# A change to a kernel

A Trainium2 kernel in Tile for eight cores. Each change is traced through the code before it is run; then its result is given, and at the end why.

## The inputs

From the reference program:

~~~python
kernel_name = 'mk_adj_ffn_d2_adj_r2_7ddf5a'
~~~

The reference program's inputs, by name, type and shape, before any split over the cores:

~~~text
x: bfloat16 [3327, 256]
adj: bfloat16 [3327, 3327]
L0_gnn_weight: bfloat16 [256, 256]
L0_gnn_bias: bfloat16 [256]
L0_gnn_node_w: bfloat16 [256, 1]
L0_gnn_edge_w: bfloat16 [256, 256]
L0_ffn_Wg: bfloat16 [256, 8]
L0_ffn_bg: bfloat16 [8]
L0_ffn_W1: bfloat16 [8, 256, 512]
L0_ffn_W3: bfloat16 [8, 256, 512]
L0_ffn_W2: bfloat16 [8, 512, 256]
L1_gnn_W: bfloat16 [256, 256]
L1_gnn_b: bfloat16 [256]
L1_ffn_gate_w: bfloat16 [8, 256]
L1_ffn_w1: bfloat16 [8, 1024, 256]
L1_ffn_b1: bfloat16 [8, 1024]
L1_ffn_w2: bfloat16 [8, 256, 1024]
L1_ffn_b2: bfloat16 [8, 256]
~~~

## The kernel

This version passes the check below.

~~~python
import concourse.bass as bass
import concourse.tile as tile
from concourse import mybir
ALU = mybir.AluOpType
ACT = mybir.ActivationFunctionType
AX = mybir.AxisListType
BF = mybir.dt.bfloat16
F32 = mybir.dt.float32
N = 3327
T = 416
D = 256
R = 8
MT = [128, 128, 128, 32]
NEG = -9000000000000000.0
GROUPS = [list(range(8))]
def input_shard_spec():
    ax = ("core_a", "core_b", "hbm")
    return {
        "L1_ffn_w1": (ax, None, None),
        "L1_ffn_w2": (ax, None, None),
    }
def kernel(tc, ins, outs):
    nc = tc.nc
    out = outs[0]
    because = "rank index is below 8"
    sp_pid = nc.sync.partition_id()
    sp_start = nc.s_assert_within(nc.sync.snap(sp_pid * T), 0, 2912, skip_runtime_bounds_check_because=because)
    sp_last = nc.s_assert_within(nc.sync.snap(sp_pid * T + (T - 1) - sp_pid // 7), 415, N - 1, skip_runtime_bounds_check_because=because)
    ac_pid = nc.scalar.partition_id()
    ac_start = nc.s_assert_within(nc.scalar.snap(ac_pid * T), 0, 2912, skip_runtime_bounds_check_because=because)
    ac_last = nc.s_assert_within(nc.scalar.snap(ac_pid * T + (T - 1) - ac_pid // 7), 415, N - 1, skip_runtime_bounds_check_because=because)
    from contextlib import ExitStack
    with ExitStack() as st:
        cpool = st.enter_context(tc.sbuf_pool(name="const", bufs=1))
        wk = st.enter_context(tc.sbuf_pool(name="work", bufs=2))
        dram = st.enter_context(tc.tile_pool(name="dram", bufs=1, space=bass.MemoryType.DRAM))
        xb = cpool.tile([128, 4, D], BF, name="xb")
        nc.sync.dma_start(out=xb[:, 0:3, :], in_=ins["x"][bass.ds(sp_start, 384), :].rearrange("(g p) d -> p g d", p=128))
        nc.sync.dma_start(out=xb[:31, 3, :], in_=ins["x"][bass.ds(sp_start + 384, 31), :])
        nc.sync.dma_start(out=xb[31:32, 3, :], in_=ins["x"][bass.ds(sp_last, 1), :])
        ew = cpool.tile([128, 2, D], BF, name="ew")
        nc.scalar.dma_start(out=ew[:], in_=ins["L0_gnn_edge_w"][:].rearrange("(k p) c -> p k c", p=128))
        gw = cpool.tile([128, 2, D], BF, name="gw")
        nc.scalar.dma_start(out=gw[:], in_=ins["L0_gnn_weight"][:].rearrange("(k p) c -> p k c", p=128))
        nw = cpool.tile([128, D], BF, name="nw")
        nc.scalar.dma_start(out=nw[:], in_=ins["L0_gnn_node_w"][:].rearrange("d o -> (o d)").partition_broadcast(128))
        bias0 = cpool.tile([128, D], BF, name="bias0")
        nc.scalar.dma_start(out=bias0[:], in_=ins["L0_gnn_bias"][:].partition_broadcast(128))
        w1n = cpool.tile([128, 2, D], BF, name="w1n")
        nc.scalar.dma_start(out=w1n[:], in_=ins["L1_gnn_W"][:].rearrange("(k p) c -> p k c", p=128))
        bias1 = cpool.tile([128, D], BF, name="bias1")
        nc.scalar.dma_start(out=bias1[:], in_=ins["L1_gnn_b"][:].partition_broadcast(128))
        wg = cpool.tile([128, 2, 8], BF, name="wg")
        nc.scalar.dma_start(out=wg[:], in_=ins["L0_ffn_Wg"][:].rearrange("(k p) e -> p k e", p=128))
        bg = cpool.tile([128, 8], BF, name="bg")
        nc.scalar.dma_start(out=bg[:], in_=ins["L0_ffn_bg"][:].partition_broadcast(128))
        gwn = cpool.tile([8, D], BF, name="gwn")
        nc.scalar.dma_start(out=gwn[:], in_=ins["L1_ffn_gate_w"][:])
        b1n = cpool.tile([64, 128], BF, name="b1n")
        nc.scalar.dma_start(out=b1n[:], in_=ins["L1_ffn_b1"][:].rearrange("e (m p) -> (e m) p", p=128))
        b2n = cpool.tile([8, D], BF, name="b2n")
        nc.scalar.dma_start(out=b2n[:], in_=ins["L1_ffn_b2"][:])
        ident = cpool.tile([128, 128], BF, name="ident")
        nc.gpsimd.memset(ident[:], 1.0)
        nc.gpsimd.affine_select(ident[:], ident[:], pattern=[[-1, 128]], compare_op=ALU.is_equal, fill=0.0, base=0, channel_multiplier=1)
        identf = cpool.tile([128, 128], F32, name="identf")
        nc.gpsimd.memset(identf[:], 1.0)
        nc.gpsimd.affine_select(identf[:], identf[:], pattern=[[-1, 128]], compare_op=ALU.is_equal, fill=0.0, base=0, channel_multiplier=1)
        onesf = cpool.tile([128, 128], F32, name="onesf")
        nc.gpsimd.memset(onesf[:], 1.0)
        nhalf = cpool.tile([128, 4], F32, name="nhalf")
        nc.gpsimd.memset(nhalf[:], -0.5)
        x = cpool.tile([128, 4, D], F32, name="x")
        xn = cpool.tile([128, 4, D], BF, name="xn")
        xnT = cpool.tile([128, 2, T], BF, name="xnT")
        adjT = cpool.tile([128, 26, T], BF, name="adjT")
        w0 = cpool.tile([128, 8, 3072], BF, name="w0")
        adj_src = ins["adj"]
        def ln_stats(src):
            mv = wk.tile([128, 4, 2], F32, name="mv")
            nc.gpsimd.memset(mv[:], 1.0)
            for g in range(4):
                m = MT[g]
                s6 = wk.tile([128, 6], F32, name="s6")
                nc.vector.bn_stats(s6[:m, :], src[:m, g, :])
                nc.vector.bn_aggr(mv[:m, g, :], s6[:m, :])
            rstd = wk.tile([128, 4], F32, name="rstd")
            nc.vector.tensor_scalar_add(rstd[:], mv[:, :, 1], 1e-5)
            nc.gpsimd.tensor_tensor(rstd[:], rstd[:], nhalf[:], ALU.pow)
            return mv, rstd
        def ln_apply(dst, src, mv, rstd):
            for g in range(4):
                m = MT[g]
                nc.vector.tensor_scalar(dst[:m, g, :], src[:m, g, :], mv[:m, g, 0:1], rstd[:m, g:g + 1], ALU.subtract, ALU.mult)
        def transpose_x(psp):
            for k in range(2):
                pt = psp.tile([128, 512], BF, name="pt")
                for g in range(4):
                    m = MT[g]
                    nc.tensor.transpose(pt[:, g * 128:g * 128 + m], xn[:m, g, k * 128:(k + 1) * 128], ident[:m, :m])
                nc.vector.tensor_copy(xnT[:, k, :], pt[:, :T])
        with ExitStack() as s2:
            ap = s2.enter_context(tc.sbuf_pool(name="att", bufs=1))
            sp = s2.enter_context(tc.sbuf_pool(name="att2", bufs=2))
            psT = s2.enter_context(tc.psum_pool(name="psT", bufs=2))
            psS = s2.enter_context(tc.psum_pool(name="psS", bufs=4))
            psO = s2.enter_context(tc.psum_pool(name="psO", bufs=2))
            adj = ap.tile([128, 4, N + 1], BF, name="adj")
            nc.vector.memset(adj[:, :, N:N + 1], 0.0)
            for g in range(4):
                m = MT[g]
                eng, stt = (nc.sync, sp_start) if g % 2 == 0 else (nc.scalar, ac_start)
                if g == 3:
                    m = 31
                    eng.dma_start(out=adj[31:32, g, :N], in_=adj_src[bass.ds(ac_last, 1), :])
                eng.dma_start(out=adj[:m, g, :N], in_=adj_src[bass.ds(stt + g * 128, m), :])
            wn = sp.tile([128, 4096], BF, name="wn", tag="S")
            nc.sync.dma_start(out=wn[:, 0:2048].rearrange("p (m d) -> p m d", m=8), in_=ins["L1_ffn_w1"][:].rearrange("o (m p) d -> p (o m) d", p=128))
            nc.scalar.dma_start(out=wn[:, 2048:4096].rearrange("p (k h) -> p k h", k=2), in_=ins["L1_ffn_w2"][:].rearrange("o (k p) h -> p (o k) h", p=128))
            mv, rstd = ln_stats(xb)
            xnf = sp.tile([128, 4, D], F32, name="xnf", tag="P")
            ln_apply(xnf, xb, mv, rstd)
            for g in range(4):
                m = MT[g]
                nc.vector.tensor_copy(xn[:m, g, :], xnf[:m, g, :])
                nc.vector.tensor_tensor(x[:m, g, :], xb[:m, g, :], bias0[:m, :], ALU.add)
            nl = ap.tile([128, 4], F32, name="nl")
            nc.gpsimd.memset(nl[:], -1e30)
            for g in range(4):
                m = MT[g]
                junk = wk.tile([128, D], F32, name="junk", bufs=1)
                nc.vector.scalar_tensor_tensor(junk[:m, :], xnf[:m, g, :], 1.0, nw[:m, :], ALU.mult, ALU.mult, accum_out=nl[:m, g:g + 1])
            transpose_x(psT)
            snd = ap.tile([128, 1600], BF, name="snd")
            srem = ap.tile([32, D], BF, name="srem")
            for c in range(2):
                ps = psS.tile([128, 512], F32, name="ps")
                for k in range(2):
                    nc.tensor.matmul(ps[:, :T], ew[:, k, c * 128:(c + 1) * 128], xnT[:, k, :], start=(k == 0), stop=(k == 1))
                nc.scalar.copy(snd[:, c * T:(c + 1) * T], ps[:, :T])
            for g in range(4):
                m = MT[g]
                ps = psS.tile([128, 512], F32, name="ps")
                for k in range(2):
                    nc.tensor.matmul(ps[:m, :D], xnT[:, k, g * 128:g * 128 + m], gw[:, k, :], start=(k == 0), stop=(k == 1))
                if g < 3:
                    nc.scalar.copy(snd[:, 832 + g * D:832 + (g + 1) * D], ps[:, :D])
                else:
                    nc.scalar.copy(srem[:, :], ps[:32, :D])
            g1 = ap.tile([128, R, 1600], BF, name="g1")
            g1r = ap.tile([128, 2, D], BF, name="g1r")
            g1n = ap.tile([128, R, 4], F32, name="g1n")
            with tc.collective(replica_groups=GROUPS, shared_outs=[g1[:], g1r[:], g1n[:]], sems=1) as cc:
                (recv,) = cc.sems
                tot = 0
                tot += cc.remote_dma_broadcast_einops(g1n[:], nl[:], remote_sem=recv, repeat="R p f -> S p R f")
                tot += cc.remote_dma_broadcast_einops(g1[:], snd[:], remote_sem=recv, repeat="R p f -> S p R f")
                for h in range(2):
                    tot += cc.remote_dma_broadcast_einops(g1r[:, h, :], srem[16 * h:16 * h + 16, :], remote_sem=recv, repeat="R p f -> S (R p) f")
                cc.wait_inc(recv, tot, acquire=[g1[:], g1r[:], g1n[:]])
            for e in range(8):
                nc.vector.tensor_copy(w0[:, e, 0:1], g1r[:, 0, 0:1])
                nc.vector.tensor_copy(w0[:, e, 1024:1025], g1r[:, 0, 0:1])
                nc.vector.tensor_copy(w0[:, e, 2048:2049], g1r[:, 0, 0:1])
                eng = nc.sync if e % 2 == 0 else nc.scalar
                eng.dma_start(out=w0[:, e, 0:1024].rearrange("p (k h) -> p k h", k=2), in_=ins["L0_ffn_W1"][e].rearrange("(k p) h -> p k h", p=128))
                eng.dma_start(out=w0[:, e, 1024:2048].rearrange("p (k h) -> p k h", k=2), in_=ins["L0_ffn_W3"][e].rearrange("(k p) h -> p k h", p=128))
                eng.dma_start(out=w0[:, e, 2048:3072].rearrange("p (m d) -> p m d", m=4), in_=ins["L0_ffn_W2"][e].rearrange("(m p) d -> p m d", p=128))
            def rem_cols(eng, src_ap, m):
                t = wk.tile([128, 256], BF, name="remt", bufs=6)
                sv = src_ap.rearrange("p (r k) -> p r k", k=T)
                for h in range(2):
                    eng.tensor_copy(t[:m, h * 128:(h + 1) * 128].rearrange("p (r k) -> p r k", k=16), sv[:, :, 384 + 16 * h:400 + 16 * h])
                return t
            def tr_cols(dst, src_ap, m, j, rem):
                if j < 24:
                    r, g = divmod(j, 3)
                    c0 = T * r + g * 128
                    v = src_ap[:, c0:c0 + 128]
                else:
                    v = rem[:m, (j - 24) * 128:(j - 23) * 128]
                nc.tensor.transpose(dst, v, ident[:m, :m])
            arem = [rem_cols(nc.gpsimd, adj[:MT[g], g, :], MT[g]) for g in range(4)]
            for j in range(26):
                pt = psT.tile([128, 512], BF, name="pt")
                for g in range(4):
                    m = MT[g]
                    tr_cols(pt[:, g * 128:g * 128 + m], adj[:m, g, :], m, j, arem[g])
                nc.scalar.copy(adjT[:, j, :], pt[:, :T])
            for g in range(4):
                m = MT[g]
                nc.vector.tensor_scalar(adj[:m, g, :N], adj[:m, g, :N], 0.0, NEG, ALU.is_le, ALU.mult)
            wl = cpool.tile([128, 4096], BF, name="wl")
            for k in range(2):
                for q in range(2):
                    pt = psT.tile([128, 512], BF, name="pt")
                    for mm in range(4):
                        m = q * 4 + mm
                        nc.tensor.transpose(pt[:, mm * 128:(mm + 1) * 128], wn[:, m * 256 + k * 128:m * 256 + k * 128 + 128], ident[:])
                    nc.scalar.copy(wl[:, k * 1024 + q * 512:k * 1024 + (q + 1) * 512], pt[:])
            for q in range(4):
                pt = psT.tile([128, 512], BF, name="pt")
                for mm in range(2):
                    for k in range(2):
                        m = q * 2 + mm
                        nc.tensor.transpose(pt[:, (mm * 2 + k) * 128:(mm * 2 + k + 1) * 128], wn[:, 2048 + k * 1024 + m * 128:2048 + k * 1024 + m * 128 + 128], ident[:])
                nc.scalar.copy(wl[:, 2048 + q * 512:2048 + (q + 1) * 512], pt[:])
            na = ap.tile([128, 4], F32, name="na")
            nc.gpsimd.affine_select(g1n[:, 7, 3:4], g1n[:, 7, 3:4], pattern=[[0, 1]], compare_op=ALU.not_equal, fill=-1e30, base=-31, channel_multiplier=1)
            pm = wk.tile([128, 1], F32, name="pm")
            nc.vector.reduce_max(pm[:], g1n[:].rearrange("p r g -> p (r g)"), axis=AX.X)
            ps = psO.tile([128, 512], F32, name="po")
            nc.tensor.transpose(ps[:1, :128], pm[:], identf[:])
            gm = wk.tile([1, 1], F32, name="gm")
            nc.vector.reduce_max(gm[:], ps[:1, :128], axis=AX.X)
            ps = psO.tile([128, 512], F32, name="po")
            nc.tensor.matmul(ps[:, :1], onesf[:1, :], gm[:], start=True, stop=True)
            ngm = wk.tile([128, 1], F32, name="ngm")
            nc.vector.tensor_scalar_mul(ngm[:], ps[:, :1], -1.0)
            ex = wk.tile([128, 32], F32, name="ex")
            exs = wk.tile([128, 1], F32, name="exs")
            nc.scalar.activation(ex[:], g1n[:].rearrange("p r g -> p (r g)"), ACT.Exp, bias=ngm[:], accum_out=exs[:])
            ps = psO.tile([128, 512], F32, name="po")
            nc.tensor.matmul(ps[:, :1], onesf[:], exs[:], start=True, stop=True)
            rs = wk.tile([128, 1], F32, name="rs")
            nc.vector.reciprocal(rs[:], ps[:, :1])
            nc.scalar.activation(na[:], nl[:], ACT.Exp, bias=ngm[:])
            nc.vector.tensor_scalar(na[:], na[:], rs[:], None, ALU.mult)
            for g in range(4):
                m = MT[g]
                S = sp.tile([128, N], F32, name="S", tag="S")
                mx = wk.tile([128, R], F32, name="mx")
                for r in range(R):
                    c0 = T * r
                    n = T - 1 if r == 7 else T
                    ps = psS.tile([128, 512], F32, name="ps")
                    for c in range(2):
                        nc.tensor.matmul(ps[:m, :n], snd[:, c * T + g * 128:c * T + g * 128 + m], g1[:, r, c * T:c * T + n], start=(c == 0), stop=(c == 1))
                    nc.vector.tensor_tensor_reduce(S[:m, c0:c0 + n], ps[:m, :n], adj[:m, g, c0:c0 + n], 1.0, -3e38, ALU.add, ALU.max, mx[:m, r:r + 1])
                nm = wk.tile([128, 1], F32, name="nm")
                nc.vector.tensor_reduce(nm[:m], mx[:m, :], AX.X, ALU.max, negate=True)
                P = sp.tile([128, N + 1], BF, name="P", tag="P")
                nc.gpsimd.memset(P[:m, N:N + 1], 0.0)
                sm = wk.tile([128, 1], F32, name="sm")
                nc.scalar.activation(P[:m, :N], S[:m, :], ACT.Exp, bias=nm[:m], accum_out=sm[:m])
                prem = rem_cols(nc.vector, P[:m, :], m)
                AT = sp.tile([128, 26, 128], BF, name="AT", bufs=1)
                for q in range(7):
                    js = list(range(q * 4, min(26, q * 4 + 4)))
                    pt = psT.tile([128, 512], BF, name="pt")
                    ptv = pt[:].rearrange("p (j i) -> p j i", i=128)
                    for i, j in enumerate(js):
                        tr_cols(ptv[:, i, :m], P[:m, :], m, j, prem)
                    nc.vector.tensor_tensor(AT[:, js[0]:js[-1] + 1, :m], ptv[:, :len(js), :m], adjT[:, js[0]:js[-1] + 1, g * 128:g * 128 + m], ALU.mult)
                po = psO.tile([128, 512], F32, name="po")
                for j in range(26):
                    if j < 24:
                        r, gg = divmod(j, 3)
                        rhs = g1[:, r, 832 + gg * D:832 + (gg + 1) * D]
                    else:
                        rhs = g1r[:, j - 24, :]
                    nc.tensor.matmul(po[:m, :D], AT[:, j, :m], rhs, start=(j == 0), stop=(j == 25))
                sc = wk.tile([128, 1], F32, name="sc")
                nc.vector.reciprocal(sc[:m], sm[:m])
                nc.vector.tensor_tensor(sc[:m], sc[:m], na[:m, g:g + 1], ALU.mult)
                nc.vector.scalar_tensor_tensor(x[:m, g, :], po[:m, :D], sc[:m], x[:m, g, :], ALU.mult, ALU.add)
        fp = st.enter_context(tc.sbuf_pool(name="ffn", bufs=2))
        psT = st.enter_context(tc.psum_pool(name="psT2", bufs=2))
        psH = st.enter_context(tc.psum_pool(name="psH", bufs=4))
        psY = st.enter_context(tc.psum_pool(name="psY", bufs=2))
        w1p = st.enter_context(tc.sbuf_pool(name="w1p", bufs=1))
        wL = w1p.tile([128, R, 4096], BF, name="wL")
        with tc.collective(replica_groups=GROUPS, shared_outs=[wL[:]], sems=1) as cc:
            (recv,) = cc.sems
            tot = cc.remote_dma_broadcast_einops(wL[:], wl[:], remote_sem=recv, repeat="R p f -> S p R f")
            cc.wait_inc(recv, tot, acquire=[wL[:]])
        w1T = cpool.tile([128, 2, D], BF, name="w1T")
        for k in range(2):
            pt = psT.tile([128, 512], BF, name="pt")
            for k2 in range(2):
                nc.tensor.transpose(pt[:, k2 * 128:(k2 + 1) * 128], w1n[:, k2, k * 128:(k + 1) * 128], ident[:])
            nc.vector.tensor_copy(w1T[:, k, :], pt[:, :D])
        gT1 = cpool.tile([128, 2, 8], BF, name="gT1")
        pt = psT.tile([128, 512], BF, name="pt")
        for k in range(2):
            nc.tensor.transpose(pt[:, k * 8:(k + 1) * 8], gwn[:, k * 128:(k + 1) * 128], ident[:8, :8])
        nc.vector.tensor_copy(gT1[:].rearrange("p k e -> p (k e)"), pt[:, :16])
        b1T = cpool.tile([128, 64], F32, name="b1T")
        pt = psT.tile([128, 512], BF, name="pt")
        nc.tensor.transpose(pt[:, :64], b1n[:], ident[:64, :64])
        nc.vector.tensor_copy(b1T[:], pt[:, :64])
        def gates(wgt, bgt):
            gt = wk.tile([128, 4, 8], F32, name="gt")
            for g in range(4):
                m = MT[g]
                ps = psY.tile([128, 512], F32, name="py")
                for k in range(2):
                    nc.tensor.matmul(ps[:m, :8], xnT[:, k, g * 128:g * 128 + m], wgt[:, k, :], start=(k == 0), stop=(k == 1))
                lg = wk.tile([128, 8], F32, name="lg")
                if bgt is not None:
                    nc.vector.tensor_tensor(lg[:m], ps[:m, :8], bgt[:m, :], ALU.add)
                else:
                    nc.vector.tensor_copy(lg[:m], ps[:m, :8])
                t8 = wk.tile([128, 8], F32, name="t8")
                nc.vector.max(t8[:m], lg[:m])
                nb = wk.tile([128, 1], F32, name="nb")
                nc.vector.tensor_scalar(nb[:m], t8[:m, 0:1], t8[:m, 1:2], -0.5, ALU.add, ALU.mult)
                th = wk.tile([128, 8], F32, name="th")
                nc.scalar.activation(th[:m], lg[:m], ACT.Tanh, bias=nb[:m])
                nc.vector.tensor_scalar(th[:m], th[:m], 0.5, 0.5, ALU.mult, ALU.add)
                nc.vector.scalar_tensor_tensor(gt[:m, g, :], lg[:m], t8[:m, 1:2], th[:m], ALU.is_ge, ALU.mult)
            return gt
        mv, rstd = ln_stats(x)
        ln_apply(xn, x, mv, rstd)
        transpose_x(psT)
        gt = gates(wg, bg)
        for e in range(8):
            hT = fp.tile([128, 4, T], BF, name="hT")
            for m4 in range(4):
                pa = psH.tile([128, 512], F32, name="ph")
                pb = psH.tile([128, 512], F32, name="ph")
                for k in range(2):
                    nc.tensor.matmul(pa[:, :T], w0[:, e, k * 512 + m4 * 128:k * 512 + m4 * 128 + 128], xnT[:, k, :], start=(k == 0), stop=(k == 1))
                for k in range(2):
                    nc.tensor.matmul(pb[:, :T], w0[:, e, 1024 + k * 512 + m4 * 128:1024 + k * 512 + m4 * 128 + 128], xnT[:, k, :], start=(k == 0), stop=(k == 1))
                sl = fp.tile([128, T], F32, name="sl")
                nc.scalar.activation(sl[:], pa[:, :T], ACT.Silu)
                nc.vector.tensor_tensor(hT[:, m4, :], pb[:, :T], sl[:], ALU.mult)
            for g in range(4):
                m = MT[g]
                py = psY.tile([128, 512], F32, name="py")
                for m4 in range(4):
                    nc.tensor.matmul(py[:m, :D], hT[:, m4, g * 128:g * 128 + m], w0[:, e, 2048 + m4 * D:2048 + (m4 + 1) * D], start=(m4 == 0), stop=(m4 == 3))
                nc.vector.scalar_tensor_tensor(x[:m, g, :], py[:m, :D], gt[:m, g, e:e + 1], x[:m, g, :], ALU.mult, ALU.add)
        mv, rstd = ln_stats(x)
        ln_apply(xn, x, mv, rstd)
        g2 = w1p.tile([128, R, 3 * D], BF, name="g2")
        g2r = w1p.tile([128, 2, D], BF, name="g2r")
        with tc.collective(replica_groups=GROUPS, shared_outs=[g2[:], g2r[:]], sems=1) as cc:
            (recv,) = cc.sems
            tot = cc.remote_dma_broadcast_einops(g2[:], xn[:, 0:3, :].rearrange("p g d -> p (g d)"), remote_sem=recv, repeat="R p f -> S p R f")
            for h in range(2):
                tot += cc.remote_dma_broadcast_einops(g2r[:, h, :], xn[16 * h:16 * h + 16, 3, :], remote_sem=recv, repeat="R p f -> S (R p) f")
            cc.wait_inc(recv, tot, acquire=[g2[:], g2r[:]])
        aggT = cpool.tile([128, 2, T], BF, name="aggT")
        pz = [psH.tile([128, 512], F32, name="ph") for _ in range(2)]
        for j in range(26):
            for c in range(2):
                if j < 24:
                    r, gg = divmod(j, 3)
                    lh = g2[:, r, gg * D + c * 128:gg * D + c * 128 + 128]
                else:
                    lh = g2r[:, j - 24, c * 128:(c + 1) * 128]
                nc.tensor.matmul(pz[c][:, :T], lh, adjT[:, j, :], start=(j == 0), stop=(j == 25))
        for c in range(2):
            nc.scalar.copy(aggT[:, c, :], pz[c][:, :T])
        for g in range(4):
            m = MT[g]
            py = psY.tile([128, 512], F32, name="py")
            for c in range(2):
                nc.tensor.matmul(py[:m, :D], aggT[:, c, g * 128:g * 128 + m], w1T[:, c, :], start=(c == 0), stop=(c == 1))
            t = fp.tile([128, D], F32, name="t")
            nc.vector.tensor_tensor(t[:m], py[:m, :D], bias1[:m, :], ALU.add)
            nc.vector.scalar_tensor_tensor(x[:m, g, :], t[:m], 0.0, x[:m, g, :], ALU.max, ALU.add)
        mv, rstd = ln_stats(x)
        ln_apply(xn, x, mv, rstd)
        transpose_x(psT)
        gt = gates(gT1, None)
        gtb = wk.tile([128, 4, 8], BF, name="gtb")
        gTt = wk.tile([8, T], BF, name="gTt")
        pt = psT.tile([128, 512], BF, name="pt")
        for g in range(4):
            m = MT[g]
            nc.vector.tensor_copy(gtb[:m, g, :], gt[:m, g, :])
            nc.tensor.transpose(pt[:8, g * 128:g * 128 + m], gtb[:m, g, :], ident[:m, :m])
        nc.vector.tensor_copy(gTt[:], pt[:8, :T])
        for g in range(4):
            m = MT[g]
            py = psY.tile([128, 512], F32, name="py")
            nc.tensor.matmul(py[:m, :D], gTt[:, g * 128:g * 128 + m], b2n[:], start=True, stop=True)
            nc.vector.tensor_tensor(x[:m, g, :], py[:m, :D], x[:m, g, :], ALU.add)
        for e in range(8):
            hT = fp.tile([128, 8, T], BF, name="hT1")
            for m8 in range(8):
                pa = psH.tile([128, 512], F32, name="ph")
                for k in range(2):
                    nc.tensor.matmul(pa[:, :T], wL[:, e, k * 1024 + m8 * 128:k * 1024 + m8 * 128 + 128], xnT[:, k, :], start=(k == 0), stop=(k == 1))
                nc.scalar.activation(hT[:, m8, :], pa[:, :T], ACT.Gelu, bias=b1T[:, e * 8 + m8:e * 8 + m8 + 1])
            for g in range(4):
                m = MT[g]
                py = psY.tile([128, 512], F32, name="py")
                for m8 in range(8):
                    nc.tensor.matmul(py[:m, :D], hT[:, m8, g * 128:g * 128 + m], wL[:, e, 2048 + m8 * D:2048 + (m8 + 1) * D], start=(m8 == 0), stop=(m8 == 7))
                nc.vector.scalar_tensor_tensor(x[:m, g, :], py[:m, :D], gt[:m, g, e:e + 1], x[:m, g, :], ALU.mult, ALU.add)
        ob = cpool.tile([128, 4, D], BF, name="ob")
        for g in range(4):
            m = MT[g]
            nc.vector.tensor_copy(ob[:m, g, :], x[:m, g, :])
        od = dram.tile([R, T, D], BF, name="od")
        with tc.collective(replica_groups=GROUPS, shared_outs=[od[:]], sems=1) as cc:
            (recv,) = cc.sems
            tot = 0
            for g in range(4):
                m = MT[g]
                tot += cc.remote_dma_broadcast_einops(od[:, g * 128:g * 128 + m, :], ob[:m, g, :], remote_sem=recv, repeat="R p f -> S R p f")
            cc.wait_inc(recv, tot, acquire=[od[:]])
        nc.sync.dma_start(out=out[0:4 * T, :], in_=od[0:4].rearrange("r t d -> (r t) d"))
        nc.scalar.dma_start(out=out[4 * T:N, :], in_=od[4:8].rearrange("r t d -> (r t) d")[:N - 4 * T, :])
~~~

## The check

Each version is built for the chip and then run in the instruction-level simulator with its race detector on. The run must end, and the outputs must be finite and agree with the reference within bounds. A version can fail by a data race, a semaphore race, a deadlock, NaN or inf, wrong values, a read of memory that it has not written, or a refusal by the build. The simulator fills memory that was never written with NaN and refuses most reads of bytes that still belong to an earlier tile. Tile gives a tile its slot at its first write; tiles of one tag take their slots in the order in which the code first writes them, while other ready work may be reordered; a deadlock over slots is found when the kernel is built.

## Change 1, to the kernel above

~~~diff
--- before.py
+++ after.py
@@ -6,6 +6,9 @@
 AX = mybir.AxisListType
 BF = mybir.dt.bfloat16
 F32 = mybir.dt.float32
+F16 = mybir.dt.float16
+ET = mybir.EngineType
+NS = 896
 N = 3327
 T = 416
 D = 256
@@ -34,7 +37,7 @@
         cpool = st.enter_context(tc.sbuf_pool(name="const", bufs=1))
         wk = st.enter_context(tc.sbuf_pool(name="work", bufs=2))
         dram = st.enter_context(tc.tile_pool(name="dram", bufs=1, space=bass.MemoryType.DRAM))
-        xb = cpool.tile([128, 4, D], BF, name="xb")
+        xb = cpool.tile([128, 4, D], BF, name="xb", tag="xb")
         nc.sync.dma_start(out=xb[:, 0:3, :], in_=ins["x"][bass.ds(sp_start, 384), :].rearrange("(g p) d -> p g d", p=128))
         nc.sync.dma_start(out=xb[:31, 3, :], in_=ins["x"][bass.ds(sp_start + 384, 31), :])
         nc.sync.dma_start(out=xb[31:32, 3, :], in_=ins["x"][bass.ds(sp_last, 1), :])
@@ -74,7 +77,7 @@
         xn = cpool.tile([128, 4, D], BF, name="xn")
         xnT = cpool.tile([128, 2, T], BF, name="xnT")
         adjT = cpool.tile([128, 26, T], BF, name="adjT")
-        w0 = cpool.tile([128, 8, 3072], BF, name="w0")
+        w0 = cpool.tile([128, 8, 3072], BF, name="w0", tag="w0")
         adj_src = ins["adj"]
         def ln_stats(src):
             mv = wk.tile([128, 4, 2], F32, name="mv")
@@ -274,6 +277,23 @@
             (recv,) = cc.sems
             tot = cc.remote_dma_broadcast_einops(wL[:], wl[:], remote_sem=recv, repeat="R p f -> S p R f")
             cc.wait_inc(recv, tot, acquire=[wL[:]])
+        ohp = st.enter_context(tc.sbuf_pool(name="ohp", bufs=1))
+        ioti = ohp.tile([128, NS], mybir.dt.int32, name="ioti", tag="oh")
+        nc.gpsimd.iota(ioti[:], pattern=[[1, NS]], base=0, channel_multiplier=0)
+        iot = ohp.tile([128, NS], F16, name="iot")
+        nc.gpsimd.tensor_copy(iot[:], ioti[:])
+        iot8 = ohp.tile([128, 8], F32, name="iot8")
+        nc.gpsimd.tensor_copy(iot8[:], ioti[:, 0:8])
+        onesb = ohp.tile([128, 128], BF, name="onesb")
+        nc.gpsimd.memset(onesb[:], 1.0)
+        tri = ohp.tile([128, 128], BF, name="tri")
+        nc.gpsimd.affine_select(tri[:], onesb[:], pattern=[[1, 128]], compare_op=ALU.is_gt, fill=0.0, base=0, channel_multiplier=-1)
+        yTp = ohp.tile([128, 2, 3 * T], BF, name="yTp")
+        nc.gpsimd.memset(yTp[:], 0.0)
+        hbp = [[ohp.tile([128, T], BF, name=f"hb{w}_{i}") for i in range(2)] for w in range(2)]
+        for w in range(2):
+            for i in range(2):
+                nc.gpsimd.memset(hbp[w][i][:], 0.0)
         w1T = cpool.tile([128, 2, D], BF, name="w1T")
         for k in range(2):
             pt = psT.tile([128, 512], BF, name="pt")
@@ -285,63 +305,195 @@
         for k in range(2):
             nc.tensor.transpose(pt[:, k * 8:(k + 1) * 8], gwn[:, k * 128:(k + 1) * 128], ident[:8, :8])
         nc.vector.tensor_copy(gT1[:].rearrange("p k e -> p (k e)"), pt[:, :16])
+        b2T = cpool.tile([128, 2, 8], F32, name="b2T")
+        pt = psT.tile([128, 512], BF, name="pt")
+        for k in range(2):
+            nc.tensor.transpose(pt[:, k * 8:(k + 1) * 8], b2n[:, k * 128:(k + 1) * 128], ident[:8, :8])
+        nc.vector.tensor_copy(b2T[:].rearrange("p k e -> p (k e)"), pt[:, :16])
         b1T = cpool.tile([128, 64], F32, name="b1T")
         pt = psT.tile([128, 512], BF, name="pt")
         nc.tensor.transpose(pt[:, :64], b1n[:], ident[:64, :64])
         nc.vector.tensor_copy(b1T[:], pt[:, :64])
-        def gates(wgt, bgt):
-            gt = wk.tile([128, 4, 8], F32, name="gt")
-            for g in range(4):
-                m = MT[g]
-                ps = psY.tile([128, 512], F32, name="py")
+        def route(layer, wgt, bgt):
+            lg = wk.tile([128, 4, 8], F32, name="lg")
+            nc.gpsimd.memset(lg[:], 0.0)
+            ps = psY.tile([128, 512], F32, name="py")
+            for g in range(4):
+                m = MT[g]
                 for k in range(2):
-                    nc.tensor.matmul(ps[:m, :8], xnT[:, k, g * 128:g * 128 + m], wgt[:, k, :], start=(k == 0), stop=(k == 1))
-                lg = wk.tile([128, 8], F32, name="lg")
+                    nc.tensor.matmul(ps[:m, g * 8:g * 8 + 8], xnT[:, k, g * 128:g * 128 + m], wgt[:, k, :], start=(k == 0), stop=(k == 1))
+            for g in range(4):
+                m = MT[g]
                 if bgt is not None:
-                    nc.vector.tensor_tensor(lg[:m], ps[:m, :8], bgt[:m, :], ALU.add)
+                    nc.vector.tensor_tensor(lg[:m, g, :], ps[:m, g * 8:g * 8 + 8], bgt[:m, :], ALU.add)
                 else:
-                    nc.vector.tensor_copy(lg[:m], ps[:m, :8])
-                t8 = wk.tile([128, 8], F32, name="t8")
-                nc.vector.max(t8[:m], lg[:m])
-                nb = wk.tile([128, 1], F32, name="nb")
-                nc.vector.tensor_scalar(nb[:m], t8[:m, 0:1], t8[:m, 1:2], -0.5, ALU.add, ALU.mult)
-                th = wk.tile([128, 8], F32, name="th")
-                nc.scalar.activation(th[:m], lg[:m], ACT.Tanh, bias=nb[:m])
-                nc.vector.tensor_scalar(th[:m], th[:m], 0.5, 0.5, ALU.mult, ALU.add)
-                nc.vector.scalar_tensor_tensor(gt[:m, g, :], lg[:m], t8[:m, 1:2], th[:m], ALU.is_ge, ALU.mult)
-            return gt
+                    nc.vector.tensor_copy(lg[:m, g, :], ps[:m, g * 8:g * 8 + 8])
+            t8 = wk.tile([128, 4, 8], F32, name="t8")
+            ix = wk.tile([128, 4, 8], mybir.dt.uint32, name="ix")
+            for g in range(4):
+                nc.vector.max(t8[:, g, :], lg[:, g, :])
+            for g in range(4):
+                nc.vector.max_index(ix[:, g, :], t8[:, g, :], lg[:, g, :])
+            ixf = wk.tile([128, 4, 2], F32, name="ixf")
+            nc.vector.tensor_copy(ixf[:], ix[:, :, 0:2])
+            i8b = iot8[:].unsqueeze(1).to_broadcast([128, 4, 8])
+            sel1 = wk.tile([128, 4, 8], F32, name="sel1")
+            sel2 = wk.tile([128, 4, 8], F32, name="sel2")
+            sel = wk.tile([128, 4, 8], BF, name="sel")
+            nc.vector.tensor_tensor(sel1[:], i8b, ixf[:, :, 0:1].to_broadcast([128, 4, 8]), ALU.is_equal)
+            nc.vector.tensor_tensor(sel2[:], i8b, ixf[:, :, 1:2].to_broadcast([128, 4, 8]), ALU.is_equal)
+            nc.vector.tensor_tensor(sel[:], sel1[:], sel2[:], ALU.add)
+            pc = psY.tile([128, 512], F32, name="py")
+            for g in range(4):
+                m = MT[g]
+                nc.tensor.matmul(pc[:, 32:40], onesb[:m, :], sel[:m, g, :], start=(g == 0), stop=(g == 3))
+            for g in range(4):
+                m = MT[g]
+                for g2 in range(g):
+                    nc.tensor.matmul(pc[:m, g * 8:g * 8 + 8], onesb[:, :m], sel[:, g2, :], start=(g2 == 0), stop=False)
+                nc.tensor.matmul(pc[:m, g * 8:g * 8 + 8], tri[:m, :m], sel[:m, g, :], start=(g == 0), stop=True)
+            cnt = wk.tile([128, 8], F32, name="cnt")
+            nc.vector.tensor_copy(cnt[:], pc[:, 32:40])
+            inc = wk.tile([128, 8], F32, name="inc")
+            nc.vector.tensor_tensor_scan(inc[:], onesf[:, 0:8], cnt[:], 0.0, ALU.mult, ALU.add)
+            off = wk.tile([128, 8], F32, name="off")
+            nc.vector.tensor_tensor(off[:], inc[:], cnt[:], ALU.subtract)
+            iv = wk.tile([128, 16], mybir.dt.int32, name="iv")
+            nc.vector.tensor_scalar(iv[:, 0:8], cnt[:], 1.0, None, ALU.max)
+            nc.vector.tensor_copy(iv[:, 8:16], off[:])
+            sl = wk.tile([128, 4, 8], F32, name="slot")
+            nc.gpsimd.memset(sl[:], 0.0)
+            for g in range(4):
+                m = MT[g]
+                nc.vector.tensor_tensor(sl[:m, g, :], pc[:m, g * 8:g * 8 + 8], off[:m, :], ALU.add)
+            s12 = wk.tile([128, 2, 4], F32, name="s12")
+            for i, sx in enumerate((sel1, sel2)):
+                tmp = wk.tile([128, 4, 8], F32, name="stmp")
+                nc.vector.tensor_tensor(tmp[:], sx[:], sl[:], ALU.mult)
+                nc.vector.tensor_reduce(s12[:, i, :], tmp[:], AX.X, ALU.add)
+            pr = wk.tile([128, 2, 4], F32, name="pr")
+            dv = wk.tile([128, 4], F32, name="dv")
+            nc.vector.tensor_tensor(dv[:], t8[:, :, 0], t8[:, :, 1], ALU.subtract)
+            th = wk.tile([128, 4], F32, name="th")
+            nc.scalar.activation(th[:], dv[:], ACT.Tanh, scale=0.5)
+            nc.vector.tensor_scalar(pr[:, 0, :], th[:], 0.5, 0.5, ALU.mult, ALU.add)
+            nc.vector.tensor_scalar(pr[:, 1, :], th[:], -0.5, 0.5, ALU.mult, ALU.add)
+            oh = ohp.tile([128, 2, 4, NS], BF, name="oh", tag="oh")
+            for g in range(4):
+                m = MT[g]
+                o2 = fp.tile([128, NS], BF, name="o2")
+                nc.vector.tensor_scalar(oh[:m, 0, g, :], iot[:m, :], s12[:m, 0, g:g + 1], pr[:m, 0, g:g + 1], ALU.is_equal, ALU.mult)
+                nc.vector.tensor_scalar(o2[:m], iot[:m, :], s12[:m, 1, g:g + 1], pr[:m, 1, g:g + 1], ALU.is_equal, ALU.mult)
+                nc.vector.tensor_tensor(oh[:m, 0, g, :], oh[:m, 0, g, :], o2[:m], ALU.add)
+                nc.vector.tensor_scalar(oh[:m, 1, g, :], oh[:m, 0, g, :], 0.0, None, ALU.is_gt)
+            base = 8 * layer
+            nreg = {}
+            for eng, et in ((nc.tensor, ET.PE), (nc.scalar, ET.Activation)):
+                vals = []
+                for q in range(2):
+                    _, v = nc.values_load_multi_w_load_instructions(iv[0:1, q * 4:q * 4 + 4], engines=[et], min_val=1, max_val=T, skip_runtime_bounds_check_because="counts of at most T tokens")
+                    vals += list(v)
+                srs = [eng.shape_register(base + e) for e in range(8)]
+                for q in range(2):
+                    eng.move_shape(srs[q * 4:q * 4 + 4], [[(1, vals[q * 4 + i])] for i in range(4)])
+                nreg[et] = srs
+            offs = {}
+            for et in (ET.DVE, ET.Activation):
+                vals = []
+                for q in range(2):
+                    _, v = nc.values_load_multi_w_load_instructions(iv[0:1, 8 + q * 4:8 + q * 4 + 4], engines=[et], min_val=0, max_val=2 * T, skip_runtime_bounds_check_because="counts of at most T tokens")
+                    vals += list(v)
+                offs[et] = vals
+            xgp = ohp.tile([128, 2, 3 * T], BF, name="xgp", tag="xgp")
+            nc.gpsimd.memset(xgp[:, :, 2 * T:], 0.0)
+            for k in range(2):
+                for c in range(2):
+                    ps = psH.tile([128, 512], F32, name="ph")
+                    for g in range(4):
+                        m = MT[g]
+                        nc.tensor.matmul(ps[:, :T], xn[:m, g, k * 128:(k + 1) * 128], oh[:m, 1, g, c * T:(c + 1) * T], start=(g == 0), stop=(g == 3))
+                    if c == 0:
+                        nc.vector.tensor_copy(xgp[:, k, c * T:(c + 1) * T], ps[:, :T])
+                    else:
+                        nc.scalar.copy(xgp[:, k, c * T:(c + 1) * T], ps[:, :T])
+            return oh, xgp, nreg, offs
+        def gate_transposes(oh):
+            PT = ohp.tile([128, 7, T], BF, name="PT")
+            for t in range(7):
+                pt = psT.tile([128, 512], BF, name="pt")
+                for g in range(4):
+                    m = MT[g]
+                    nc.tensor.transpose(pt[:, g * 128:g * 128 + m], oh[:m, 0, g, t * 128:(t + 1) * 128], ident[:m, :m])
+                nc.scalar.copy(PT[:, t, :], pt[:, :T])
+            return PT
+        def combine(PT):
+            ysc = ohp.tile([128, 7, D], BF, name="ysc", tag="xgp")
+            for t in range(7):
+                pt = psT.tile([128, 512], BF, name="pt")
+                for k in range(2):
+                    nc.tensor.transpose(pt[:, k * 128:(k + 1) * 128], yTp[:, k, t * 128:(t + 1) * 128], ident[:])
+                nc.vector.tensor_copy(ysc[:, t, :], pt[:, :D])
+            for g in range(4):
+                m = MT[g]
+                py = psY.tile([128, 512], F32, name="py")
+                for t in range(7):
+                    nc.tensor.matmul(py[:m, :D], PT[:, t, g * 128:g * 128 + m], ysc[:, t, :], start=(t == 0), stop=(t == 6))
+                nc.vector.tensor_tensor(x[:m, g, :], py[:m, :D], x[:m, g, :], ALU.add)
+        def unpack(e, xgp, offs):
+            xe = fp.tile([128, 2, T], BF, name="xe")
+            nc.vector.tensor_copy(xe[:], xgp[:, :, bass.ds(offs[ET.DVE][e], T)])
+            return xe
+        def sh(ap, srs, e):
+            return ap.shape_from_register(srs[e])
         mv, rstd = ln_stats(x)
         ln_apply(xn, x, mv, rstd)
         transpose_x(psT)
-        gt = gates(wg, bg)
-        for e in range(8):
+        oh, xgp, nreg, offs = route(0, wg, bg)
+        PR, AR = nreg[ET.PE], nreg[ET.Activation]
+        PT = gate_transposes(oh)
+        def l0_up(e):
+            xe = unpack(e, xgp, offs)
             hT = fp.tile([128, 4, T], BF, name="hT")
             for m4 in range(4):
-                pa = psH.tile([128, 512], F32, name="ph")
-                pb = psH.tile([128, 512], F32, name="ph")
-                for k in range(2):
-                    nc.tensor.matmul(pa[:, :T], w0[:, e, k * 512 + m4 * 128:k * 512 + m4 * 128 + 128], xnT[:, k, :], start=(k == 0), stop=(k == 1))
-                for k in range(2):
-                    nc.tensor.matmul(pb[:, :T], w0[:, e, 1024 + k * 512 + m4 * 128:1024 + k * 512 + m4 * 128 + 128], xnT[:, k, :], start=(k == 0), stop=(k == 1))
-                sl = fp.tile([128, T], F32, name="sl")
-                nc.scalar.activation(sl[:], pa[:, :T], ACT.Silu)
-                nc.vector.tensor_tensor(hT[:, m4, :], pb[:, :T], sl[:], ALU.mult)
-            for g in range(4):
-                m = MT[g]
+                hh = []
+                for w in range(2):
+                    pa = psH.tile([128, 512], F32, name="ph")
+                    for k in range(2):
+                        c0 = w * 1024 + k * 512 + m4 * 128
+                        nc.tensor.matmul(sh(pa[:, :T], PR, e), w0[:, e, c0:c0 + 128], sh(xe[:, k, :], PR, e), start=(k == 0), stop=(k == 1))
+                    hb = hbp[w][(e * 4 + m4) % 2]
+                    nc.scalar.activation(sh(hb[:], AR, e), sh(pa[:, :T], AR, e), ACT.Silu if w == 0 else ACT.Identity)
+                    hh.append(hb)
+                nc.vector.tensor_tensor(hT[:, m4, :], hh[0][:], hh[1][:], ALU.mult)
+            return hT
+        def l0_down(e, hT):
+            for k in range(2):
                 py = psY.tile([128, 512], F32, name="py")
                 for m4 in range(4):
-                    nc.tensor.matmul(py[:m, :D], hT[:, m4, g * 128:g * 128 + m], w0[:, e, 2048 + m4 * D:2048 + (m4 + 1) * D], start=(m4 == 0), stop=(m4 == 3))
-                nc.vector.scalar_tensor_tensor(x[:m, g, :], py[:m, :D], gt[:m, g, e:e + 1], x[:m, g, :], ALU.mult, ALU.add)
+                    c0 = 2048 + m4 * D + k * 128
+                    nc.tensor.matmul(sh(py[:, :T], PR, e), w0[:, e, c0:c0 + 128], sh(hT[:, m4, :], PR, e), start=(m4 == 0), stop=(m4 == 3))
+                nc.scalar.copy(yTp[:, k, bass.ds(offs[ET.Activation][e], T)], py[:, :T])
+        prev = None
+        for e in range(8):
+            hT = l0_up(e)
+            if prev is not None:
+                l0_down(e - 1, prev)
+            prev = hT
+        l0_down(7, prev)
+        nc.gpsimd.memset(yTp[:, :, 2 * T:NS], 0.0)
+        combine(PT)
         mv, rstd = ln_stats(x)
         ln_apply(xn, x, mv, rstd)
-        g2 = w1p.tile([128, R, 3 * D], BF, name="g2")
-        g2r = w1p.tile([128, 2, D], BF, name="g2r")
-        with tc.collective(replica_groups=GROUPS, shared_outs=[g2[:], g2r[:]], sems=1) as cc:
+        wb = cpool.tile([128, 24576], BF, name="wb", tag="w0")
+        g2 = wb[:, 0:6144].rearrange("p (r f) -> p r f", r=8)
+        g2r = wb[:, 6144:6656].rearrange("p (h f) -> p h f", h=2)
+        h1T = [wb[:, 8192 + 3328 * i:8192 + 3328 * (i + 1)].rearrange("p (m t) -> p m t", m=8) for i in range(2)]
+        with tc.collective(replica_groups=GROUPS, shared_outs=[wb[:]], sems=1) as cc:
             (recv,) = cc.sems
-            tot = cc.remote_dma_broadcast_einops(g2[:], xn[:, 0:3, :].rearrange("p g d -> p (g d)"), remote_sem=recv, repeat="R p f -> S p R f")
+            tot = cc.remote_dma_broadcast_einops(g2, xn[:, 0:3, :].rearrange("p g d -> p (g d)"), remote_sem=recv, repeat="R p f -> S p R f")
             for h in range(2):
                 tot += cc.remote_dma_broadcast_einops(g2r[:, h, :], xn[16 * h:16 * h + 16, 3, :], remote_sem=recv, repeat="R p f -> S (R p) f")
-            cc.wait_inc(recv, tot, acquire=[g2[:], g2r[:]])
+            cc.wait_inc(recv, tot, acquire=[wb[:]])
         aggT = cpool.tile([128, 2, T], BF, name="aggT")
         pz = [psH.tile([128, 512], F32, name="ph") for _ in range(2)]
         for j in range(26):
@@ -365,34 +517,36 @@
         mv, rstd = ln_stats(x)
         ln_apply(xn, x, mv, rstd)
         transpose_x(psT)
-        gt = gates(gT1, None)
-        gtb = wk.tile([128, 4, 8], BF, name="gtb")
-        gTt = wk.tile([8, T], BF, name="gTt")
-        pt = psT.tile([128, 512], BF, name="pt")
-        for g in range(4):
-            m = MT[g]
-            nc.vector.tensor_copy(gtb[:m, g, :], gt[:m, g, :])
-            nc.tensor.transpose(pt[:8, g * 128:g * 128 + m], gtb[:m, g, :], ident[:m, :m])
-        nc.vector.tensor_copy(gTt[:], pt[:8, :T])
-        for g in range(4):
-            m = MT[g]
-            py = psY.tile([128, 512], F32, name="py")
-            nc.tensor.matmul(py[:m, :D], gTt[:, g * 128:g * 128 + m], b2n[:], start=True, stop=True)
-            nc.vector.tensor_tensor(x[:m, g, :], py[:m, :D], x[:m, g, :], ALU.add)
-        for e in range(8):
-            hT = fp.tile([128, 8, T], BF, name="hT1")
+        oh, xgp, nreg, offs = route(1, gT1, None)
+        PR, AR = nreg[ET.PE], nreg[ET.Activation]
+        PT = gate_transposes(oh)
+        def l1_up(e):
+            xe = unpack(e, xgp, offs)
+            hT = h1T[e % 2]
             for m8 in range(8):
                 pa = psH.tile([128, 512], F32, name="ph")
                 for k in range(2):
-                    nc.tensor.matmul(pa[:, :T], wL[:, e, k * 1024 + m8 * 128:k * 1024 + m8 * 128 + 128], xnT[:, k, :], start=(k == 0), stop=(k == 1))
-                nc.scalar.activation(hT[:, m8, :], pa[:, :T], ACT.Gelu, bias=b1T[:, e * 8 + m8:e * 8 + m8 + 1])
-            for g in range(4):
-                m = MT[g]
+                    c0 = k * 1024 + m8 * 128
+                    nc.tensor.matmul(sh(pa[:, :T], PR, e), wL[:, e, c0:c0 + 128], sh(xe[:, k, :], PR, e), start=(k == 0), stop=(k == 1))
+                nc.scalar.activation(sh(hT[:, m8, :], AR, e), sh(pa[:, :T], AR, e), ACT.Gelu, bias=b1T[:, e * 8 + m8:e * 8 + m8 + 1])
+            return hT
+        def l1_down(e, hT):
+            for k in range(2):
                 py = psY.tile([128, 512], F32, name="py")
                 for m8 in range(8):
-                    nc.tensor.matmul(py[:m, :D], hT[:, m8, g * 128:g * 128 + m], wL[:, e, 2048 + m8 * D:2048 + (m8 + 1) * D], start=(m8 == 0), stop=(m8 == 7))
-                nc.vector.scalar_tensor_tensor(x[:m, g, :], py[:m, :D], gt[:m, g, e:e + 1], x[:m, g, :], ALU.mult, ALU.add)
-        ob = cpool.tile([128, 4, D], BF, name="ob")
+                    c0 = 2048 + m8 * D + k * 128
+                    nc.tensor.matmul(sh(py[:, :T], PR, e), wL[:, e, c0:c0 + 128], sh(hT[:, m8, :], PR, e), start=(m8 == 0), stop=(m8 == 7))
+                nc.vector.tensor_scalar(yTp[:, k, bass.ds(offs[ET.DVE][e], T)], py[:, :T], b2T[:, k, e:e + 1], None, ALU.add)
+        prev = None
+        for e in range(8):
+            hT = l1_up(e)
+            if prev is not None:
+                l1_down(e - 1, prev)
+            prev = hT
+        l1_down(7, prev)
+        nc.gpsimd.memset(yTp[:, :, 2 * T:NS], 0.0)
+        combine(PT)
+        ob = cpool.tile([128, 4, D], BF, name="ob", tag="xb")
         for g in range(4):
             m = MT[g]
             nc.vector.tensor_copy(ob[:m, g, :], x[:m, g, :])
~~~

### Trace

1. The diff in order.
   - Constants: `F16`, `ET`, `NS = 896` are added.
   - `xb` gets `tag="xb"` and later holds `ob`; `w0` gets `tag="w0"` and later holds `wb`.
   - New pool `ohp` (bufs=1): `ioti`/`oh` on tag `oh`, `iot`, `iot8`, `onesb`, `tri`, `yTp`, four `hb` tiles.
   - `b2T` is added to `cpool`.
   - `gates` becomes `route`: top-2 indices, counts, slots, one-hot `oh`, shape registers, offsets, `xgp`.
   - `gate_transposes` writes `PT`; `combine` writes `ysc` on tag `xgp`; `unpack` writes `xe`.
   - The layer 0 experts use register-shaped matmuls, `hbp` and `yTp`.
   - `g2`, `g2r` and `h1T` become views of `wb`; the layer 1 experts follow the same scheme.
   - `w1p` loses `g2` and `g2r`; `fp` loses `sl` and `hT1`.

2. Iota, `tri` and constants. `affine_select(tri[:], onesb[:], pattern=[[1, 128]], compare_op=ALU.is_gt, channel_multiplier=-1)` keeps entry (p, j) where j − p > 0. Row p=0 keeps j=1..127, p=64 keeps 65..127, p=127 keeps none. As lhsT it gives an exclusive prefix. `iot` in fp16 holds 0..895, all exact. `yTp` and `hb` are set whole on GpSimd, in SBUF, which is legal.

3. Counts and prefixes in `pc`. Columns 32:40 take a group of four matmuls with the start flag at g=0. For g=0 `tri` starts its own group. For g=3 the order is g2=0 (start), 1, 2, then `tri` (stop). Does a later start wipe an earlier group? By the Trainium skill's PSUM page, a first matmul clears bits of its bank and quadrants, not data. Each group is finished before the next starts, and TensorE matmuls complete in program order. The sums survive. `sel` rows 32..127 of g=3 come from the zeroed `lg`, but only `sel[:m, 3]` is contracted.

4. Slots. 416 tokens times 2 choices give 832 slots, so `s12` is at most 831, below 896. The offset is at most 832 and 832 + 416 = 1248 = 3T, the width of `xgp` and `yTp`. `xgp` columns 0..831 are written by c=0 and c=1, and 832..1247 by the memset. No out-of-bounds access appears.

5. Tags. `oh` of layer 0 follows `ioti`, whose readers are the copies to `iot` and `iot8`. Tag `xgp` runs xgp, ysc, xgp, ysc, and each predecessor is last read before the successor's first write (`unpack(7)` before `combine`, then `combine` before route 1). `wb` follows the last `w0` read in `l0_down(7)`. `h1T` starts at element 8192, past `g2r`'s end at 6656, and ends at 14848. No cycle over slots is seen.

6. Layer 0 trips. For e=0, `hb` index (e*4+m4) % 2 alternates 0, 1, 0, 1. The Silu and Identity write n columns, and the product reads all 416; older columns are finite because of the memset. For e=4 the same holds. In `l0_down`, however, `sh(py[:, :T], PR, e)` writes only n columns, about 104 on average, while `nc.scalar.copy(yTp[:, k, bass.ds(...)], py[:, :T])` reads 416. Who writes columns n..415 of this tile? No printed line does. The values copied are covered by later experts in ascending offset and by the final memset of 832..895, so they would not reach the result. The read itself still touches columns that this tile did not write, unless the builder or simulator counts the full static pattern as written, which the printed lines do not show. A possible memory-read failure, left open.

7. Layer 1 does the same: `nc.vector.tensor_scalar(yTp[...], py[:, :T], b2T...)` over columns the matmul did not reach. `h1T` is read only through the same counts as it is written, so that part closes.

8. Space, in bytes per partition, once the `att` pools are closed. `cpool`:
   - `xb`/`ob` 2048, `ew` 1024, `gw` 1024, `nw` 512, `bias0` 512, `w1n` 1024, `bias1` 512: 6656.
   - `wg` 32, `bg` 32, `gwn` 512, `b1n` 256, `b2n` 512: 8000.
   - `ident` 256, `identf` 512, `onesf` 512, `nhalf` 32: 9312.
   - `x` 4096, `xn` 2048, `xnT` 1664, `adjT` 21632: 38752.
   - `w0`/`wb` 49152, `wl` 8192: 96096.
   - `w1T` 1024, `gT1` 32, `b1T` 256, `b2T` 64, `aggT` 1664: 99136.

9. The other live pools.
   - `wk`: `remt` 3072, `junk` 1024, older small tiles 2 × 512, route tiles 2 × 1280: 7680.
   - `ffn`: `o2` 1792, `xe` 1664, `hT` 3328, `t` 1024 make 7808, times 2: 15616.
   - `w1p`: `wL` 8 × 4096 × 2 = 65536.
   - `ohp`: `oh` 2 × 4 × 896 × 2 = 14336, `iot` 1792, `iot8` 32, `onesb` 256, `tri` 256, `yTp` 4992, `hb` 3328, `PT` 5824, `xgp` 4992: 35808.
   - Sum: 99136 + 7680 + 15616 + 65536 + 35808 = 223776.

10. The limit. The Trainium skill's SBUF page gives 224 KiB active and about 208 KiB usable after the DMA-descriptor scratch: 212992 bytes. The sum is 10784 over. As a cross-check, the kernel before the change: `cpool` 101120 (with `ob`, without `b2T`), `wk` 7424, `ffn` 25344, `w1p` 78848, total 212736. That fits by 256 bytes, so the limit agrees with the passing version. Its `att` phase is also no larger than the limit.

11. Does some tag close the excess? `g2`, `g2r`, `hT1`, `sl` and the separate `ob` are already out of the sum: 13312 from `w1p`, 9728 net from `ffn`, 1984 net from `cpool`, 25024 less in all. `wk` grows by 256 and `ohp` brings 35808, so the net growth is 11040 against 256 free. `wl` is dead by then, but shares no tag, and the pools `cpool`, `wk`, `ffn`, `w1p` and `ohp` are all open together under `st`.

12. Weighing. The space excess is met at build, before any run, and holds on every schedule. The partly written `py` tiles would come only in the simulator. If the allocator grants the full 224 KiB, 223776 would fit and the `py` read would decide. The forecast is a refusal by the build for lack of SBUF.

Verdict before the run: the build refuses it (chance of passing: 24 in 100).

### Result

The version was refused by the build.

~~~text
ValueError: Not enough space for pool "ohp" with 34.96875 kb per partition, max_allocated=0 in MemoryType.SB. There was 24.28125 kb per partition left
Pool allocated at kernel.py:316
~~~

## Trying a fix

Steps 8 to 10 found this: `ohp` asks for 34.96875 kb, their 35808 bytes, with 24.28125 kb left, so 10944 bytes must go. `PT` can follow dead `wl`, `t` can share `o2`, and attention-only `remt` and `junk` belong in `att`: 11968 bytes.

~~~diff
--- before.py
+++ after.py
@@ -132,5 +132,5 @@
             for g in range(4):
                 m = MT[g]
-                junk = wk.tile([128, D], F32, name="junk", bufs=1)
+                junk = ap.tile([128, D], F32, name="junk", bufs=1)
                 nc.vector.scalar_tensor_tensor(junk[:m, :], xnf[:m, g, :], 1.0, nw[:m, :], ALU.mult, ALU.mult, accum_out=nl[:m, g:g + 1])
             transpose_x(psT)
@@ -171,5 +171,5 @@
                 eng.dma_start(out=w0[:, e, 2048:3072].rearrange("p (m d) -> p m d", m=4), in_=ins["L0_ffn_W2"][e].rearrange("(m p) d -> p m d", p=128))
             def rem_cols(eng, src_ap, m):
-                t = wk.tile([128, 256], BF, name="remt", bufs=6)
+                t = ap.tile([128, 256], BF, name="remt", bufs=6)
                 sv = src_ap.rearrange("p (r k) -> p r k", k=T)
                 for h in range(2):
@@ -194,5 +194,5 @@
                 m = MT[g]
                 nc.vector.tensor_scalar(adj[:m, g, :N], adj[:m, g, :N], 0.0, NEG, ALU.is_le, ALU.mult)
-            wl = cpool.tile([128, 4096], BF, name="wl")
+            wl = cpool.tile([128, 4096], BF, name="wl", tag="wl")
             for k in range(2):
                 for q in range(2):
@@ -382,5 +382,5 @@
             for g in range(4):
                 m = MT[g]
-                o2 = fp.tile([128, NS], BF, name="o2")
+                o2 = fp.tile([128, NS], BF, name="o2", tag="o2")
                 nc.vector.tensor_scalar(oh[:m, 0, g, :], iot[:m, :], s12[:m, 0, g:g + 1], pr[:m, 0, g:g + 1], ALU.is_equal, ALU.mult)
                 nc.vector.tensor_scalar(o2[:m], iot[:m, :], s12[:m, 1, g:g + 1], pr[:m, 1, g:g + 1], ALU.is_equal, ALU.mult)
@@ -419,5 +419,5 @@
             return oh, xgp, nreg, offs
         def gate_transposes(oh):
-            PT = ohp.tile([128, 7, T], BF, name="PT")
+            PT = cpool.tile([128, 7, T], BF, name="PT", tag="wl")
             for t in range(7):
                 pt = psT.tile([128, 512], BF, name="pt")
@@ -512,5 +512,5 @@
             for c in range(2):
                 nc.tensor.matmul(py[:m, :D], aggT[:, c, g * 128:g * 128 + m], w1T[:, c, :], start=(c == 0), stop=(c == 1))
-            t = fp.tile([128, D], F32, name="t")
+            t = fp.tile([128, D], F32, name="t", tag="o2")
             nc.vector.tensor_tensor(t[:m], py[:m, :D], bias1[:m, :], ALU.add)
             nc.vector.scalar_tensor_tensor(x[:m, g, :], t[:m], 0.0, x[:m, g, :], ALU.max, ALU.add)
~~~

`ohp` falls to 29984 bytes and the space left rises by 6144 to 31008, so 1024 bytes remain. The attention phase keeps its total, since `remt` and `junk` only change pools. `wl` is last read by its broadcast before `PT` is written, and the `o2` and `t` rounds do not overlap. The main risk is the second fault of steps 6 and 7: partly written `py` tiles read over all 416 columns. Chance of passing: 66 in 100.

The patched version read memory that it had not written, or went out of bounds.

~~~text
concourse.bass_interp.WorkerFailure: Worker process crashed during simulation: 1 (exit code 1), 2 (exit code 1), 3 (exit code 1), 4 (exit code 1), 5 (exit code 1), 6 (exit code 1), 7 (exit code 1), 8 (exit code 1)
Worker 1 raised RuntimeError: Attempt to read data for psum tensor py_1446 (id: 146) accessed memory that's potentially conflicting with
- po_752 (line 258, id: 77)
- po_982 (line 258, id: 109)
(The other workers' errors are in this exception's `raised`, and on stderr.)
~~~

### A second try, on top of the first

The first fault is gone: the build fits, and the fault of steps 6 and 7, which it hid, now shows. The message refuses a read of `py_1446` that meets `po_752` and `po_982`. In `l0_down`, `sh(py[:, :T], PR, e)` writes only the expert's token count of columns, but `nc.scalar.copy` reads all 416. The attention phase wrote `po[:m, :D]`, 256 columns, likely in the same bank, and those past the count were never taken over by `py`. `l1_down` repeats the slip before its `tensor_scalar`. Every column read must first be written. A VectorE memset of `py[:, :T]` before the matmuls does so in both places; the matmuls with the start flag overwrite it. Other operands either are read through the same count or were filled whole. GpSimd cannot write PSUM.

~~~diff
--- before.py
+++ after.py
@@ -470,4 +470,5 @@
             for k in range(2):
                 py = psY.tile([128, 512], F32, name="py")
+                nc.vector.memset(py[:, :T], 0.0)
                 for m4 in range(4):
                     c0 = 2048 + m4 * D + k * 128
@@ -534,4 +535,5 @@
             for k in range(2):
                 py = psY.tile([128, 512], F32, name="py")
+                nc.vector.memset(py[:, :T], 0.0)
                 for m8 in range(8):
                     c0 = 2048 + m8 * D + k * 128
~~~

The memset takes all 416 columns for the new `py`, so the full-width reads meet only its own bytes. Columns past the count carry zero, or the bias in layer 1; later experts at ascending offsets and the final memset of 832..895 cover them before `combine`. No SBUF is added. The remaining risks are an unseen fault later in layer 1 or in the `wb` collective, and wrong values from routing. Chance of passing: 77 in 100.

The patched version passed the check.

The pass confirms both repairs together; neither was passed alone, and the patched version was not run on a chip. It cures the space fault and defines every `py` column that is read. Each memset is a VectorE write the matmuls wait for. "cover them before `combine`" is too wide: columns 896..1247 of `yTp` may stay, but `combine` reads only 0..895. By step 6's argument the stale columns never reach an output, so the memsets change no result: they answer the simulator's rule on reads, while the space repair is what lets the program be built.

## Why change 1 failed

Pools open together must fit at once: the message sets this rule, and the Trainium skill's SBUF page agrees with its approximate 208 KiB. Before the change `cpool`, `wk`, `ffn` and `w1p` held 212,736 bytes by step 10's counts and there was no `ohp`.

The second rule is the simulator's: most reads of bytes that still belong to an earlier tile are refused until the new tile writes them. Before the change every `py` read had the extent of its matmul, such as `py[:m, :D]`, so none went past what was written.

On a chip. The build refuses this version, so no program exists and nothing reaches a chip.

The trace in hindsight. The forecast was right, by the right cause: steps 8 to 11 decided it. Step 10 is false in "10784 over": the message gives 10,944. With step 9's counts for the other pools, the message implies a limit of 212,832 bytes, so "fits by 256 bytes" in step 10 and "256 free" in step 11 are both 96. Step 12's doubt about "the full 224 KiB" is settled: it is not granted. Step 6 is too wide in "covered by later experts in ascending offset and by the final memset of 832..895": columns 896..1247 of `yTp` may stay, but `combine` does not read them, so its conclusion holds. Step 6's open question is settled too: once the space fitted, the read of `py` columns past the count was refused. The patched version clears `py[:, :T]` before the matmuls of both layers.

To carry over. When a change opens a new pool beside others held to the end, add every open pool in bytes first; here the passing kernel had only 96 bytes spare, so tiles dead by then had to give up their room. When a matmul's width comes from a register, check that each later read of its tile stays within what was written.
